# A change to a kernel

A Trainium2 kernel in raw Bass. Each change is traced through the code before it is run; then its result is given, and at the end why.

## The inputs

From the reference program:

~~~python
kernel_name = 'mk_gnn_ffn_d1_gnn_r8_321a0a'
~~~

The reference program's inputs, by name, type and shape:

~~~text
x: float32 [6250, 512]
src: int32 [106250]
dst: int32 [106250]
L0_gnn_W_self: float32 [512, 512]
L0_gnn_b_self: float32 [512]
L0_gnn_W_neigh: float32 [512, 512]
L0_gnn_gamma: float32 [512]
L0_gnn_beta: float32 [512]
L0_gnn_alpha: float32 []
L0_ffn_gate_weight: float32 [16, 512]
L0_ffn_w1: float32 [16, 256, 512]
L0_ffn_w2: float32 [16, 512, 256]
~~~

## The kernel

This version passes the check below. Parts that the changes do not touch are left out, as marked.

~~~python
import concourse.bass as bass
from concourse import mybir
from contextlib import ExitStack
P = 128
N, D, EXPERTS, FF = 6250, 512, 16, 256
EDGES = 106250
CHUNKS = D // P
TILES = -(-N // P)
TAIL = N - (TILES - 1) * P
HALF = 4
UNROLL = 2 * HALF
ROUNDS = (TILES - 1) // UNROLL
GT = 4
GE_EDGES = GT * P
GROUPS = -(-EDGES // GE_EDGES)
GROUP_CHUNKS = -(-GROUPS // P)
STEPS = GROUPS + TILES
GRING = 4
BODY = 4
STEP_ROUNDS = STEPS // BODY
STEP_REST = STEPS - BODY * STEP_ROUNDS
HOTS = BODY
SLOTS = -(-2 * N // P) + EXPERTS
RING = 3
CAP = (TILES + 1) * P
DUMMY = EXPERTS * CAP
SCALE = 1024.0
TOP = 2.0 ** 13
EPS = 1e-5
CREDIT = UNROLL
assert STEP_REST <= 2 and STEP_ROUNDS > TILES and TILES == UNROLL * ROUNDS + 1 and SLOTS % RING == 0
def ready(i):
    return CREDIT + i + 1
def reuse(i, ring):
    return CREDIT - ring + i + 1
def masks(q, n):
    return HALF * q + n
class Count:
    def __init__(self, eng, sem, start):
        self.eng, self.sem, self.start, self.n = eng, sem, start, 0
    def link(self, ins):
        ins.then_inc(self.sem, 1)
        self.n += 1
        self.eng.wait_ge(self.sem, self.start + self.n)
class Part:
    def __init__(self, q, par, n=HALF, rows=P):
        self.q, self.par, self.n, self.rows = q, par, n, rows
    def tile(self, b):
        return HALF * self.q + b
def build(nc, x, src, dst, w_self, b_self, w_neigh, gamma, beta, alpha, gate_t, w1_t, w2_t, out):
    f32, f16, bf16, i32 = mybir.dt.float32, mybir.dt.float16, mybir.dt.bfloat16, mybir.dt.int32
    ALU = mybir.AluOpType
    ACT = mybir.ActivationFunctionType
    X = mybir.AxisListType.X
    ds = bass.ds
    ctx = ExitStack()
    with ctx:
        def sem(name):
            return ctx.enter_context(nc.semaphore(name))
        def sems(name, n):
            return [sem(f"{name}{i}") for i in range(n)]
        def sb(name, shape, dt=f32):
            return ctx.enter_context(nc.sbuf_tensor(name, shape, dt))
        table = nc.dram_tensor("table", [N, 2 * D], f16).ap()
        self_d = nc.dram_tensor("self_d", [TILES * P, D], f32).ap()
        resid_d = nc.dram_tensor("resid_d", [TILES * P, D], f32).ap()
        bucket = nc.dram_tensor("bucket", [DUMMY + P, 2 * D], f16).ap()
        w1_parts = nc.dram_tensor("w1_parts", [EXPERTS * P, CHUNKS * 2 * FF], f16).ap()
        agg = sb("agg", [P, TILES, D + 1])
        wparts = sb("wparts", [P, 2, 2, CHUNKS, D], f16)
        wsp, wnp = wparts[:, 0, :, :, :], wparts[:, 1, :, :, :]
        gwp = sb("gwp", [P, 2, CHUNKS, EXPERTS], f16)
        gammab = sb("gammab", [P, D])
        betab = sb("betab", [P, D])
# ... lines 75 to 80 left out
        before = sb("before", [P, EXPERTS + 1])
# ... lines 82 to 105 left out
        WORK = 18320
        work = sb("work", [P, WORK])
        place = [0]
        def cut(words, start=None):
            if start is not None:
                place[0] = start
            a = place[0]
            place[0] += words
            assert place[0] <= WORK, place[0]
            return work[:, a:a + words]
# ... lines 116 to 118 left out
        TABLES = GROUPS * GT + (STEPS + 2) * GT + 3 * STEPS + GROUP_CHUNKS * P
        idx_all = cut(GROUPS * GT, WORK - TABLES).bitcast(i32)
        dstrel = cut((STEPS + 2) * GT)
        jrow, slotrow, readyrow = (cut(STEPS).bitcast(i32) for _ in range(3))
        finrow = cut(GROUP_CHUNKS * P).bitcast(i32)
        scratch = agg[:, :, :].rearrange("p t n -> p (t n)")
        b_at = [0]
        def cut_b(words):
            b_at[0] += words
            return scratch[:, b_at[0] - words:b_at[0]]
# ... lines 129 to 142 left out
        DIRTY = -(-b_at[0] // (D + 1))
        gath = cut(GRING * GT * D, 0).bitcast(f16).rearrange("p (g w n) -> p g w n", g=GRING, w=GT)
        hot = cut(HOTS * GT * P // 2).bitcast(f16).rearrange("p (h w n) -> p h w n", h=HOTS, w=GT)
        cxp = cut(D).bitcast(f16)
        RAW_AT = UNROLL * D + HALF * D + UNROLL * D
        assert place[0] <= RAW_AT
        wst = cut((2 * D + EXPERTS) * CHUNKS, RAW_AT)
        ws, wn, gw = (wst[:, a * CHUNKS:b * CHUNKS].rearrange("p (c n) -> p c n", c=CHUNKS)
                      for a, b in ((0, D), (D, 2 * D), (2 * D, 2 * D + EXPERTS)))
        bself = cut(D)
        assert place[0] <= WORK - TABLES
        place[0] = RAW_AT
        cxt = cut(D).bitcast(f16).rearrange("p (a c n) -> p a c n", a=2, c=CHUNKS)
        cs = cut(D)
        stage = cut(CHUNKS * FF).rearrange("p (c n) -> p c n", c=CHUNKS)
        staged = cut(CHUNKS * FF).bitcast(f16).rearrange("p (c a n) -> p c a n", c=CHUNKS, a=2)
        cr = cut(D)
        assert place[0] <= RAW_AT + (2 * D + EXPERTS) * CHUNKS
        D_AT = WORK - 11130
        scaled = cut(2 * D, D_AT).rearrange("p (b n) -> p b n", b=2)
        aggt = cut(2 * D).bitcast(f16).rearrange("p (b a c n) -> p b a c n", b=2, a=2, c=CHUNKS)
        sbuf = cut(2 * D).rearrange("p (b n) -> p b n", b=2)
        rbuf = cut(2 * D).rearrange("p (b n) -> p b n", b=2)
        below = cut(2 * D).rearrange("p (b n) -> p b n", b=2)
        x2f = cut(2 * D).rearrange("p (b n) -> p b n", b=2)
        x2 = cut(HALF * D).bitcast(f16).rearrange("p (b n) -> p b n", b=HALF)
        x2t = cut(2 * D).bitcast(f16).rearrange("p (b a c n) -> p b a c n", b=2, a=2, c=CHUNKS)
        GE = HALF * EXPERTS
        def small():
            return cut(GE).rearrange("p (b e) -> p b e", b=HALF)
# ... lines 173 to 177 left out
        run = cut((HALF + 1) * EXPERTS // 2).bitcast(bf16).rearrange("p (b e) -> p b e", b=HALF + 1)
        w1 = cut(CHUNKS * EXPERTS * FF, 0).bitcast(f16).rearrange("p (e c a n) -> p e c a n", e=EXPERTS, c=CHUNKS, a=2)
        W1E = CHUNKS * FF
        EARLY = D_AT // W1E
        hid = cut(RING * FF).rearrange("p (b n) -> p b n", b=RING)
# ... lines 183 to 185 left out
        xf = old[:, 0:RING * 2 * D].rearrange("p (b n) -> p b n", b=RING)
        xft = old[:, RING * 2 * D:2 * RING * 2 * D].rearrange("p (b a c n) -> p b a c n", b=RING, a=2, c=CHUNKS)
        rowk = sb("rowk", [1, SLOTS], i32)
        expk = sb("expk", [1, SLOTS], i32)
# ... lines 190 to 199 left out
        STACKED = TILES * 8 * EXPERTS
        stack = old[:, 0:STACKED].bitcast(bf16).rearrange("p (t n) -> p t n", t=TILES)
        after = old[:, STACKED:STACKED + 4 * 448].bitcast(f32)
# ... lines 203 to 208 left out
        ps = ctx.enter_context(nc.psum_tensor("ps", [P, 8, 512], f32))
        def bank16(b, dt=f16):
            return ps[:, b, :].bitcast(dt)
# ... lines 212 to 218 left out
        v_ld, v_max, v_hi, v_lo, v_st = [sem(f"v_{n}") for n in ("ld", "max", "hi", "lo", "st")]
        c_g = sems("c_g", GRING * GT)
        c_step, c_sum, c_hot, c_ready, c_free = [sem(f"c_{n}") for n in ("step", "sum", "hot", "ready", "free")]
        c_x, c_r, c_xp, c_t, c_xt, c_mm, c_s, c_rs, c_ss = [sem(f"c_{n}") for n in ("x", "r", "xp", "t", "xt", "mm", "s", "rs", "ss")]
        d_s, d_r = sems("d_s", 2), sems("d_r", 2)
        d_inv, d_sc, d_t, d_hi, d_lo, d_mm, d_h = [sem(f"d_{n}") for n in ("inv", "sc", "t", "hi", "lo", "mm", "h")]
# ... lines 225 to 232 left out
        f_t, f_xt, f_mm, f_hid, f_hot, f_acc, f_end = [sem(f"f_{n}") for n in
                                                      ("t", "xt", "mm", "hid", "hot", "acc", "end")]
        g_w2 = sems("g_w2", 4)
        g_mean, g_tr, g_trs, g_diag, g_y, g_ys, g_rep, g_yst = [sem(f"g_{n}") for n in
# ... lines 237 to 240 left out
        def rounds(eng, body):
            with eng.Fori(0, ROUNDS) as it:
                body(it, UNROLL, P)
            body(ROUNDS, 1, TAIL)
        def halves(it, n, rows):
            return [Part(2 * it + h, h, min(HALF, n - h * HALF), rows) for h in range(-(-n // HALF))]
        LAST = 2 * ROUNDS
        def pipeline(eng, step):
            tail = Part(LAST, 0, 1, TAIL)
            step(Part(0, 0), None, None)
            step(Part(1, 1), Part(0, 0), None)
            with eng.Fori(0, ROUNDS - 1) as it:
                step(Part(2 * it + 2, 0), Part(2 * it + 1, 1), Part(2 * it, 0))
                step(Part(2 * it + 3, 1), Part(2 * it + 2, 0), Part(2 * it + 1, 1))
            step(tail, Part(LAST - 1, 1), Part(LAST - 2, 0))
            step(None, tail, Part(LAST - 1, 1))
            step(None, None, tail)
        def beside(eng, body):
            with eng.Fori(0, EXPERTS) as it:
                body(it, P, "max")
            with eng.Fori(EXPERTS, 2 * EXPERTS) as it:
                body(it, P, "split")
            with eng.Fori(2 * EXPERTS, TILES - 1) as it:
                body(it, P, None)
            body(TILES - 1, TAIL, None)
            with eng.Fori(TILES, STEP_ROUNDS) as it:
                body(it, 0, None)
            body(STEP_ROUNDS, 0, None, STEP_REST)
        def chunks16(a, rows):
            return a.rearrange("p (a c n) -> p a c n", a=2, c=CHUNKS)[:, :, :, 0:rows]
        block = ctx.enter_context(nc.Block())
        @block.sync
        def _(sp):
# ... lines 274 to 287 left out
            def load_x(it, b, rows):
                i = UNROLL * it + b
                sp.wait_ge(a_norm, reuse(i, UNROLL))
                sp.dma_start(xin[0:rows, b, :], x[ds(i * P, rows), :]).then_inc(a_x[b], 16)
            def store_table(it, b, rows):
                i = UNROLL * it + b
                sp.wait_ge(a_lo, ready(i))
                sp.dma_start(table[ds(i * P, rows), :], tb[0:rows, b, :]).then_inc(a_st[b], 16)
# ... lines 296 to 316 left out
            def arrived(g):
                for w in range(GT):
                    sp.wait_ge(c_g[g % GRING * GT + w], 16 * (g // GRING + 1))
                sp.sem_inc(c_ready, 1)
            sp.wait_ge(b_row, 1)
# ... lines 322 to 333 left out
            def load_w1(lo, hi):
                for e in range(lo, hi):
                    sp.dma_start(w1[:, e, :, :, :].rearrange("p c a n -> p (c a n)"), w1_parts[e * P:(e + 1) * P, :]).then_inc(e_w1, 16)
            def load_d(nxt, cur, prev):
                if nxt:
                    for b in range(nxt.n):
                        i = nxt.tile(b)
                        sp.wait_ge(d_h, reuse(i, 2))
                        sp.dma_start(sbuf[0:nxt.rows, b % 2, :], self_d[ds(i * P, nxt.rows), :]).then_inc(d_s[b % 2], 16)
                        if cur and b < cur.n:
                            load_r(cur, b)
                    if cur is None and prev is None:
                        load_w1(0, EARLY)
                elif cur:
                    load_r(cur, 0)
            def load_r(part, b):
                i = part.tile(b)
                sp.wait_ge(d_x1, reuse(i, 2))
                sp.dma_start(rbuf[0:part.rows, b % 2, :], resid_d[ds(i * P, part.rows), :]).then_inc(d_r[b % 2], 16)
            def load_step(nxt, cur, prev):
                load_d(nxt, cur, prev)
                if nxt and cur:
                    for b in range(nxt.n, cur.n):
                        load_r(cur, b)
# ... lines 358 to 379 left out
            def store_out(it, n, rows):
                for b in range(n):
                    i = UNROLL * it + b
                    sp.wait_ge(g_x, ready(i))
                    sp.dma_start(out[ds(i * P, rows), :], agg[0:rows, ds(i, 1), 0:D]).then_inc(g_out, 16)
# ... lines 385 to 387 left out
        def _(pool):
# ... lines 389 to 420 left out
            def low(it, n, rows):
                for b in range(n):
                    i = UNROLL * it + b
                    pool.wait_ge(a_norm, ready(i))
                    pool.tensor_tensor(tb[0:rows, b, D:2 * D], xs[0:rows, b % HALF, :], tb[0:rows, b, 0:D],
                                       ALU.subtract).then_inc(a_lo, 1)
# ... lines 427 to 430 left out
            for g in range(GROUPS):
                if g >= GRING:
                    pool.wait_ge(c_free, g - GRING + 1)
                for w in range(GT):
                    t = GT * g + w
                    pool.indirect_dma_start(
                        out=gath[:, g % GRING, w, :], out_offset=None, in_=table[:, :],
                        in_offset=bass.IndirectOffsetOnAxis(ap=idx_all[:, t:t + 1], axis=0)).then_inc(c_g[g % GRING * GT + w], 16)
            share = P // (2 * HALF)
            for n, done in enumerate(d_sc1 + d_sc2):
                pool.dma_start(bucket[DUMMY + n * share:DUMMY + (n + 1) * share, :],
                               zero[n * share:(n + 1) * share, :].bitcast(f16)).then_inc(done, 16)
            def route(nxt, cur, prev):
                if nxt:
                    r = slice(0, nxt.rows)
                    for b in range(nxt.n):
                        i = nxt.tile(b)
# ... lines 448 to 451 left out
                    for b in range(nxt.n):
                        i = nxt.tile(b)
# ... lines 454 to 466 left out
                if cur:
                    for b in range(cur.n):
                        i = cur.tile(b)
# ... lines 470 to 481 left out
        def _(act):
# ... lines 483 to 486 left out
            def norm(it, n, rows):
                for part in halves(it, n, rows):
                    act.wait_ge(a_stat, part.q + 1)
                    for m in range(part.n):
                        b = part.par * HALF + m
                        i = part.tile(m)
                        act.wait_ge(a_x[b], 16 * (it + 1))
                        act.wait_ge(a_lo, reuse(i, HALF))
                        act.activation(xs[0:rows, m, :], xin[0:rows, b, :], ACT.Identity,
                                       bias=gb[0:rows, 0, b:b + 1], scale=gs[0:rows, 0, b:b + 1])
                        act.wait_ge(a_st[b], 16 * (it + 1))
                        act.activation(tb[0:rows, b, 0:D], xin[0:rows, b, :], ACT.Identity,
                                       bias=gb[0:rows, 0, b:b + 1], scale=gs[0:rows, 0, b:b + 1]).then_inc(a_norm, 1)
            rounds(act, norm)
            act.wait_ge(b_done, 1)
            def side(it, rows, w1_turn, n=BODY):
                if w1_turn == "max":
                    act.wait_ge(v_max, it + 1)
                    act.dma_start(stage[:, :, :], w1_t[:, ds(it * FF, FF)].rearrange("(c p) n -> p c n", p=P)).then_inc(v_ld, 16)
                elif w1_turn == "split":
                    act.wait_ge(v_max, EXPERTS + 1)
                    act.wait_ge(v_lo, it - EXPERTS + 1)
                    act.dma_start(stage[:, :, :], w1_t[:, ds((it - EXPERTS) * FF, FF)].rearrange("(c p) n -> p c n", p=P)
                                  ).then_inc(v_ld, 16)
                if not rows:
                    return
                i = it
                act.wait_ge(c_t, i + 1)
                act.dma_start(cxp[0:rows, :], table[ds(i * P, rows), :]).then_inc(c_xp, 16)
                act.wait_ge(c_rs, 16 * (i + 1))
                act.dma_start(cr[0:rows, :], x[ds(i * P, rows), :]).then_inc(c_x, 16)
                if w1_turn == "split":
                    act.wait_ge(w_scale, 2)
                    act.wait_ge(v_ld, 16 * (it + 1))
                    act.wait_ge(v_st, 16 * (it - EXPERTS + 1))
                    act.activation(staged[:, :, 0, :], stage[:, :, :], ACT.Copy, scale=wscale[:, 3:4]).then_inc(v_hi, 1)
                act.wait_ge(c_t, i + 2)
                act.wait_ge(c_mm, i + 1)
                act.copy(cxt[:, :, :, 0:rows], chunks16(bank16(4), rows)).then_inc(c_xt, 1)
                act.wait_ge(c_x, 16 * (i + 1))
                act.nop(nofuse=True)
                act.activation(cr[0:rows, :], cr[0:rows, :], ACT.Identity, bias=nmr[0:rows, ds(i, 1)],
                               scale=rstd1[0:rows, ds(i, 1)]).then_inc(c_r, 1)
                if w1_turn == "split":
                    act.wait_ge(v_lo, it - EXPERTS + 2)
                    act.dma_start(w1_parts[ds((it - EXPERTS) * P, P), :], staged[:, :, :, :].rearrange("p c a n -> p (c a n)")
                                  ).then_inc(v_st, 16)
                act.wait_ge(c_r, i + 1)
                act.dma_start(resid_d[ds(i * P, rows), :], cr[0:rows, :]).then_inc(c_rs, 16)
                act.wait_ge(c_s, i + 2)
                act.dma_start(self_d[ds(i * P, rows), :], cs[0:rows, :]).then_inc(c_ss, 16)
            act.wait_ge(w_scale, 1)
            act.activation(wsp[:, 0, :, :], ws[:, :, :], ACT.Copy, scale=wscale[:, 0:1])
            act.activation(wnp[:, 0, :, :], wn[:, :, :], ACT.Copy, scale=wscale[:, 1:2])
            act.activation(gwp[:, 0, :, :], gw[:, :, :], ACT.Copy, scale=wscale[:, 2:3]).then_inc(w_hi, 1)
            act.wait_ge(w_lo, 1)
            for b in range(UNROLL):
                act.wait_ge(a_st[b], 16 * (1 + ROUNDS + (b == 0)))
            beside(act, side)
            act.wait_ge(d_inv, 1)
            def dense(nxt, cur, prev):
                def scale(b):
                    i, r = nxt.tile(b), slice(0, nxt.rows)
                    act.wait_ge(d_t, reuse(i, 2))
                    act.nop(nofuse=True)
                    act.activation(scaled[r, b % 2, :].unsqueeze(1), agg[r, ds(i, 1), 0:D], ACT.Copy,
                                   scale=inv[r, ds(i, 1)]).then_inc(d_sc, 1)
                def high(b):
                    i = nxt.tile(b)
                    act.wait_ge(d_t, ready(i))
                    act.wait_ge(d_mm, reuse(i, 2))
                    act.copy(aggt[:, b % 2, 0, :, 0:nxt.rows],
                             ps[:, b % 2, :].rearrange("p (c n) -> p c n", c=CHUNKS)[:, :, 0:nxt.rows]).then_inc(d_hi, 1)
                def leaky(b):
                    i, r = cur.tile(b), slice(0, cur.rows)
                    slot = agg[r, ds(i, 1), 0:D]
                    act.wait_ge(d_bt, ready(i))
                    act.wait_ge(d_x1, reuse(i, 2))
                    act.nop(nofuse=True)
                    act.activation(below[r, b % 2, :].unsqueeze(1), slot, ACT.Relu, scale=-1.0).then_inc(d_pr, 1)
                if nxt:
                    scale(0)
                    for b in range(nxt.n):
                        if b + 1 < nxt.n:
                            scale(b + 1)
                        high(b)
                        if cur and b < cur.n:
                            leaky(b)
                if cur:
                    for b in range(nxt.n if nxt else 0, cur.n):
                        leaky(b)
                if nxt:
                    act.wait_ge(d_stat, nxt.q + 1)
                    act.nop(nofuse=True)
                    for b in range(nxt.n):
                        i, r, c = nxt.tile(b), slice(0, nxt.rows), b
                        slot = agg[r, ds(i, 1), 0:D]
                        act.activation(slot, slot, ACT.Identity, bias=gb[r, nxt.par, c:c + 1],
                                       scale=gs[r, nxt.par, c:c + 1]).then_inc(d_hn, 1)
                if cur:
                    if not nxt:
                        act.wait_ge(d_stat, cur.q + 2)
                        act.nop(nofuse=True)
                    r = slice(0, cur.rows)
                    def norm2(b):
                        i, c = cur.tile(b), HALF + b
                        act.wait_ge(d_x2l, reuse(i, 2))
                        act.wait_ge(d_sc1[b], 16 * (cur.q + 1))
                        act.wait_ge(d_sc2[b], 16 * (cur.q + 1))
                        act.nop(nofuse=True)
                        slot = agg[r, ds(i, 1), 0:D]
                        act.activation(x2f[r, b % 2, :].unsqueeze(1), slot, ACT.Identity,
                                       bias=gb[r, 1 - cur.par, c:c + 1], scale=gs[r, 1 - cur.par, c:c + 1])
                        act.activation(x2[r, b, 0:D].unsqueeze(1), slot, ACT.Identity,
                                       bias=gb[r, 1 - cur.par, c:c + 1], scale=gs[r, 1 - cur.par, c:c + 1]).then_inc(d_x2, 1)
                    def move_x2(b):
                        i = cur.tile(b)
                        act.wait_ge(d_t2, ready(i))
                        act.wait_ge(d_lg, reuse(i, 2))
                        act.copy(x2t[:, b % 2, :, :, 0:cur.rows], chunks16(bank16(4 + b % 2), cur.rows)).then_inc(d_xt, 1)
                    for b in range(cur.n):
                        norm2(b)
                        if b > 1:
                            move_x2(b - 2)
                    for b in range(max(cur.n - 2, 0), cur.n):
                        move_x2(b)
            pipeline(act, dense)
            act.wait_ge(g_ex, 1)
            act.activation(top[:, 1, :], top[:, 1, :], ACT.Exp, scale=wscale[:, 6:7]).then_inc(g_exd, 1)
            with act.Fori(0, SLOTS // RING) as it:
                for b in range(RING):
                    k = RING * it + b
                    act.wait_ge(f_mm, RING + k + 1)
                    act.wait_ge(f_acc, k + 1)
                    act.activation(hid[:, b, :], ps[:, 3 + b, 0:FF], ACT.Silu, scale=wscale[:, 7:8]).then_inc(f_hid, 1)
            act.wait_ge(g_tr, 1)
            act.copy(es2[:, 0:2 * EXPERTS], ps[:, 7, 0:2 * EXPERTS]).then_inc(g_trs, 1)
            def mix(it, n, rows):
                for b in range(n):
                    i = UNROLL * it + b
                    act.wait_ge(g_rt, ready(i))
                    act.wait_ge(g_o, reuse(i, 2))
                    act.copy(mixt[:, b % 2, 0:rows], ps[:, 1 + b % 2, 0:rows]).then_inc(g_rts, 1)
            rounds(act, mix)
        @block.tensor
        def _(pe):
            for s in (d_t, d_mm, d_t2, d_lg, g_rt, g_o):
                pe.sem_inc(s, CREDIT)
            pe.sem_inc(c_step, HOTS)
            pe.sem_inc(c_t, 1)
            pe.sem_inc(c_mm, 1)
            pe.sem_inc(f_mm, RING)
            pe.sem_inc(f_t, RING)
            pe.sem_inc(f_acc, RING)
            NJ = TILES - 1
            pe.wait_ge(s_const, 2)
            pe.wait_ge(b_cmp, 1)
            for c in range(GROUP_CHUNKS):
                last = pe.matmul(ps[0:NJ, 6, 0:1], passed[:, c, :], ones[:, 0:1], start=c == 0,
                                 stop=c == GROUP_CHUNKS - 1)
            last.then_inc(b_cnt, 1)
            for c in range(GROUP_CHUNKS):
                for w in range(GT):
                    last = pe.transpose(ps[:, c, w * P:(w + 1) * P], srcf[:, c, w * P:(w + 1) * P], ident[:, :])
            last.then_inc(b_idx, 1)
            pe.wait_ge(b_later, 1)
            pe.matmul(ps[:, 7, 0:STEPS], ones[0:NJ, :], later[0:NJ, :], start=True, stop=True).then_inc(b_jb, 1)
            pe.wait_ge(b_hit, 1)
            for w in range(GT):
                for c in range(GROUP_CHUNKS):
                    last = pe.matmul(ps[:, 2 + w, 0:STEPS], dstf[:, c, w * P:(w + 1) * P], hit[:, c, :],
                                     start=c == 0, stop=c == GROUP_CHUNKS - 1)
            last.then_inc(b_rel, 1)
            pe.wait_ge(b_fin, 1)
            for c in range(GROUP_CHUNKS):
                last = pe.matmul(ps[0:1, 6, c * P:(c + 1) * P], fin[:, c:c + 1], ident[:, :], start=True, stop=True)
            last.then_inc(b_row, 1)
            def powers(n, cols, turns):
                pe.wait_ge(w_max, turns)
                pe.transpose(ps[0:n, 6, 0:P], cols, ident[:, :]).then_inc(w_tr, 1)
                pe.wait_ge(w_diag, turns)
                pe.matmul(ps[:, 6, 256:256 + 2 * n], ones[0:n, :], wpow[0:n, 4:4 + 2 * n], start=True, stop=True).then_inc(w_bc, 1)
            powers(3, wmax[:, 0:3], 1)
            pe.wait_ge(b_done, 1)
            def split_mm(to, left, right, n):
                last = None
                for c in range(n):
                    for a, w in ((0, 0), (0, 1), (1, 0)):
                        last = pe.matmul(to, left(a, c), right(w, c), start=c == 0 and a == 0 and w == 0,
                                         stop=c == n - 1 and a == 1)
                return last
            def step(it, s):
                k = BODY * it + s
                r = 2 * (s % 2)
                at = pe.value_load(slotrow[0:1, ds(k, 1)], min_val=0, max_val=GRING - 1)
                here = pe.value_load(readyrow[0:1, ds(k, 1)], min_val=1, max_val=GROUPS)
                pe.wait_ge(c_hot, k + 1)
                pe.wait_ge(c_sum, k + 1)
                pe.wait_ge(c_ready, here)
                for w in range(GT):
                    oh = hot[:, s, w, :]
                    for half in range(2):
                        pe.matmul(ps[:, r, :].unsqueeze(1), oh, gath[:, ds(at, 1), w, half * D:(half + 1) * D],
                                  start=w == 0 and half == 0, stop=w == GT - 1 and half == 1)
                for w in range(GT):
                    last = pe.matmul(ps[:, r + 1, 0:1], hot[:, s, w, :], onesh[:, :], start=w == 0, stop=w == GT - 1)
                last.then_inc(c_step, 1)
            def side_turn(i, rows):
                pe.wait_ge(c_xp, 16 * (i + 1))
                pe.wait_ge(c_xt, i + 1)
                for k in range(2 * CHUNKS):
                    last = pe.transpose(bank16(4)[:, k * P:k * P + rows], cxp[0:rows, k * P:(k + 1) * P], identh[0:rows, 0:rows])
                last.then_inc(c_t, 1)
            def side_project(i, rows):
                pe.wait_ge(c_xt, i + 2)
                pe.wait_ge(c_s, i + 1)
                split_mm(ps[0:rows, 5, :], lambda a, c: cxt[:, a, c, 0:rows], lambda w, c: wsp[:, w, c, :],
                         CHUNKS).then_inc(c_mm, 1)
            def body(it, rows, w1_turn, n=BODY):
                for s in range(n):
                    step(it, s)
                    if rows and s == 1:
                        side_turn(it, rows)
                    if rows and s == 2:
                        side_project(it, rows)
            pe.wait_ge(w_lo, 1)
            with pe.Fori(0, EXPERTS) as it:
                body(it, P, "max")
            powers(1, wmax[:, 2:3], 2)
            with pe.Fori(EXPERTS, TILES - 1) as it:
                body(it, P, None)
            body(TILES - 1, TAIL, None)
            with pe.Fori(TILES, STEP_ROUNDS) as it:
                body(it, 0, None)
            body(STEP_ROUNDS, 0, None, STEP_REST)
            pe.wait_ge(d_inv, 1)
            def dense(nxt, cur, prev):
                def turn_agg(b):
                    i, r = nxt.tile(b), nxt.rows
                    pe.wait_ge(d_sc, ready(i))
                    pe.wait_ge(d_lo, reuse(i, 2))
                    for c in range(CHUNKS):
                        last = pe.transpose(ps[:, b % 2, c * P:c * P + r], scaled[0:r, b % 2, c * P:(c + 1) * P],
                                            ident[0:r, 0:r])
                    last.then_inc(d_t, 1)
                def project(b):
                    i, r = nxt.tile(b), nxt.rows
                    pe.wait_ge(d_lo, ready(i))
                    pe.wait_ge(d_h, reuse(i, 2))
                    split_mm(ps[0:r, 2 + b % 2, :], lambda a, c: aggt[:, b % 2, a, c, 0:r], lambda w, c: wnp[:, w, c, :],
                             CHUNKS).then_inc(d_mm, 1)
                def turn_x2(b):
                    i, r = cur.tile(b), cur.rows
                    pe.wait_ge(d_x2l, ready(i))
                    pe.wait_ge(d_xt, reuse(i, 2))
                    for k in range(2 * CHUNKS):
                        last = pe.transpose(bank16(4 + b % 2)[:, k * P:k * P + r], x2[0:r, b, k * P:(k + 1) * P],
                                            identh[0:r, 0:r])
                    last.then_inc(d_t2, 1)
                def gate(b):
                    i, r = cur.tile(b), cur.rows
                    pe.wait_ge(d_xt, ready(i))
                    at = (cur.par * HALF + b) * EXPERTS
                    split_mm(ps[0:r, 6, at:at + EXPERTS], lambda a, c: x2t[:, b % 2, a, c, 0:r],
                             lambda w, c: gwp[:, w, c, :], CHUNKS).then_inc(d_lg, 1)
                if nxt:
                    turn_agg(0)
                    for b in range(nxt.n):
                        if b + 1 < nxt.n:
                            turn_agg(b + 1)
                        project(b)
                if prev:
                    pe.wait_ge(d_mask, masks(prev.q, prev.n))
                    n, r = prev.n, prev.rows
                    pe.matmul(ps[0:r, 7, 0:n * EXPERTS], before16[0:r, 0:r], mask[0:r, 0:n, :].rearrange("p b e -> p (b e)"),
                              start=True, stop=False)
                    pe.matmul(ps[0:r, 7, 0:n * EXPERTS], ones16[:, 0:r], run[:, 0:n, :].rearrange("p b e -> p (b e)"),
                              start=False, stop=True).then_inc(d_pos, 1)
                if cur:
                    turn_x2(0)
                    for b in range(cur.n):
                        if b + 1 < cur.n:
                            turn_x2(b + 1)
                        gate(b)
            pipeline(pe, dense)
            pe.wait_ge(d_row, LAST + 1)
            pe.matmul(ps[0:EXPERTS, 6, 0:1], run[:, 0, :], ones16[:, 0:1], start=True, stop=True)
            pe.matmul(ps[0:1, 7, 0:EXPERTS], ones16[:, 0:1], run[:, 0, :], start=True, stop=True).then_inc(e_cnt, 1)
            pe.wait_ge(e_n, 1)
            pe.matmul(ps[0:EXPERTS + 1, 6, 1:2], before[0:EXPERTS, :], es[0:EXPERTS, 1:2], start=True, stop=True)
            pe.matmul(ps[0:EXPERTS + 1, 7, 0:1], shift[:, :], es[0:EXPERTS, 1:2], start=True, stop=True).then_inc(e_base, 1)
            pe.wait_ge(e_reach, 1)
            pe.matmul(ps[:, 0, 0:SLOTS], ones[0:EXPERTS + 1, :], reach[:, :], start=True, stop=True)
            pe.matmul(ps[0:1, 1, 0:SLOTS], es[0:EXPERTS + 1, 3:4], reach[:, :], start=True, stop=True).then_inc(e_list, 1)
            pe.wait_ge(e_w1, 16 * EXPERTS)
            pe.wait_ge(e_done, 1)
            def turn(it, b):
                k = RING * it + b
                pe.wait_ge(f_x[b], 16 * (it + 1))
                pe.wait_ge(f_xt, k + 1)
                for j in range(2 * CHUNKS):
                    last = pe.transpose(bank16(b)[:, j * P:(j + 1) * P], xf[:, b, j * P:(j + 1) * P], identh[:, :])
                last.then_inc(f_t, 1)
            def hidden(it, b):
                k = RING * it + b
                e = pe.value_load(expk[0:1, ds(k, 1)], min_val=0, max_val=EXPERTS - 1)
                pe.wait_ge(f_xt, RING + k + 1)
                pe.wait_ge(f_hid, k + 1)
                split_mm(ps[:, 3 + b, 0:FF].unsqueeze(1), lambda a, c: xft[:, b, a, c, :], lambda w, c: w1[:, ds(e, 1), c, w, :],
                         CHUNKS).then_inc(f_mm, 1)
            def collect(it, b):
                k = RING * it + b
                pe.wait_ge(f_hid, RING + k + 1)
                pe.wait_ge(f_hot, k + 1)
                pe.matmul(ps[0:EXPERTS, 6, 0:FF], hotk[:, b, :], hid[:, b, :], start=False, stop=False,
                          skip_group_check=True).then_inc(f_acc, 1)
            pe.matmul(ps[0:EXPERTS, 6, 0:FF], zero[:, 0:EXPERTS], zero[:, 0:FF], start=True, stop=False, skip_group_check=True)
            with pe.Fori(0, SLOTS // RING) as it:
                for b in range(RING):
                    turn(it, b)
                    if b:
                        hidden(it, b - 1)
                    if b > 1:
                        collect(it, b - 2)
                hidden(it, RING - 1)
                collect(it, RING - 2)
                collect(it, RING - 1)
            pe.matmul(ps[0:EXPERTS, 6, 0:FF], zero[:, 0:EXPERTS], zero[:, 0:FF], start=False, stop=True,
                      skip_group_check=True).then_inc(f_end, 1)
            pe.wait_ge(g_mean, 1)
            for c in range(FF // P):
                last = pe.transpose(ps[:, 7, c * EXPERTS:(c + 1) * EXPERTS], mean[0:EXPERTS, c * P:(c + 1) * P],
                                    ident[0:EXPERTS, 0:EXPERTS])
            last.then_inc(g_tr, 1)
            pe.wait_ge(g_diag, 1)
            for e in range(EXPERTS):
                if e % 4 == 0:
                    pe.wait_ge(g_w2[e // 4], 16 * 4)
                for c in range(FF // P):
                    last = pe.matmul(ps[0:EXPERTS, 0, :], diag[:, c, e, :], w2[:, e, c, :],
                                     start=e == 0 and c == 0, stop=e == EXPERTS - 1 and c == FF // P - 1)
            last.then_inc(g_y, 1)
            pe.wait_ge(g_ys, 1)
            pe.matmul(ps[:, 5, :], rep[0:EXPERTS, :], y16[0:EXPERTS, :], start=True, stop=True).then_inc(g_rep, 1)
            pe.wait_ge(g_yst, 1)
            def mix(it, n, rows):
                def turn_weights(b):
                    i = UNROLL * it + b
                    pe.wait_ge(g_rts, reuse(i, 2))
                    pe.matmul(ps[:, 1 + b % 2, 0:rows].unsqueeze(1), stack[0:rows, ds(i, 1), :], identb[0:rows, 0:rows],
                              start=True, stop=True).then_inc(g_rt, 1)
                def combine(b):
                    i = UNROLL * it + b
                    pe.wait_ge(g_rts, ready(i))
                    pe.wait_ge(g_x, reuse(i, 2))
                    pe.matmul(ps[0:rows, 3 + b % 2, :], mixt[:, b % 2, 0:rows], ystack[:, :],
                              start=True, stop=True).then_inc(g_o, 1)
                turn_weights(0)
                for b in range(n):
                    if b + 1 < n:
                        turn_weights(b + 1)
                    combine(b)
            rounds(pe, mix)
        @block.vector
        def _(dve):
            for s in (d_lo, d_h, d_lk, d_x1, g_x):
                dve.sem_inc(s, CREDIT)
            dve.sem_inc(c_sum, 2)
            dve.sem_inc(c_s, 1)
            dve.sem_inc(v_max, 1)
            dve.sem_inc(v_lo, 1)
            dve.sem_inc(f_xt, RING)
            ln = Count(dve, v_link, 0)
            NJ = TILES - 1
            dve.wait_ge(s_edge, 16 * 8)
            dve.tensor_copy(srcf[:, :, :], srci[:, :, :])
            ln.link(dve.tensor_copy(dstf[:, :, :], dsti[:, :, :]))
            ln.link(dve.tensor_reduce(most[:, :], dstf[:, :, :], X, ALU.max))
            dve.wait_ge(s_const, 1)
            LASTC = slice(GROUP_CHUNKS - 1, GROUP_CHUNKS)
            ln.link(dve.tensor_scalar(turn[:, :], iota_p[:, LASTC], float(GROUPS), 1e6, ALU.is_ge, ALU.mult))
            ln.link(dve.tensor_tensor(most[:, LASTC], most[:, LASTC], turn[:, :], ALU.add))
            dve.tensor_tensor(passed[:, :, :], bounds[:, :].unsqueeze(1).to_broadcast([P, GROUP_CHUNKS, NJ]),
                              most[:, :].unsqueeze(2).to_broadcast([P, GROUP_CHUNKS, NJ]), ALU.is_gt).then_inc(b_cmp, 1)
            dve.wait_ge(b_cnt, 1)
            ln.link(dve.tensor_tensor(turn[0:NJ, :], ps[0:NJ, 6, 0:1], iota_p[0:NJ, 0:1], ALU.add))
            dve.tensor_scalar(later[0:NJ, :], kvals[0:NJ, :], turn[0:NJ, :], None, ALU.is_gt).then_inc(b_later, 1)
            dve.wait_ge(b_idx, 1)
            for c in range(GROUP_CHUNKS):
                n = min(P, GROUPS - c * P)
                dve.tensor_copy(idx_all[:, c * GE_EDGES:c * GE_EDGES + n * GT].rearrange("p (g w) -> p w g", w=GT),
                                ps[:, c, :].rearrange("p (w g) -> p w g", w=GT)[:, :, 0:n])
            dve.wait_ge(b_jb, 1)
            ln.link(dve.tensor_copy(jall[:, :], ps[:, 7, 0:STEPS]))
            dve.tensor_copy(jrow[0:1, :], jall[0:1, :])
            ln.link(dve.tensor_tensor(tall[:, :], kvals[:, :], jall[:, :], ALU.subtract))
            for c in range(GROUP_CHUNKS):
                last = dve.tensor_scalar(hit[:, c, :], tall[:, :], iota_p[:, c:c + 1], None, ALU.is_equal)
            last.then_inc(b_hit, 1)
            for c in range(GROUP_CHUNKS):
                last = dve.tensor_scalar(upto[:, c, :], tall[:, :], iota_p[:, c:c + 1], None, ALU.is_le)
            ln.link(last)
            dve.tensor_reduce(fin[:, :], upto[:, :, :], X, ALU.add).then_inc(b_fin, 1)
            ln.link(dve.tensor_copy(tint[0:1, :], tall[0:1, :]))
            dve.tensor_scalar(slotrow[0:1, :], tint[0:1, :], GRING - 1, None, ALU.bitwise_and)
            dve.tensor_scalar(readyrow[0:1, :], tall[0:1, :], float(GROUPS - 1), 1.0, ALU.min, ALU.add)
            dve.memset(dstrel[:, STEPS * GT:(STEPS + 2) * GT], 0.0)
            dve.wait_ge(b_rel, 1)
            ln.link(dve.scalar_tensor_tensor(dstrel[:, 0:STEPS * GT].rearrange("p (k w) -> p w k", w=GT),
                                             jall[:, :].unsqueeze(1).to_broadcast([P, GT, STEPS]), -float(P),
                                             ps[:, 2:2 + GT, 0:STEPS], ALU.mult, ALU.add))
            dve.wait_ge(b_row, 1)
            ln.link(dve.tensor_scalar(finrow[0:1, :], ps[0:1, 6, 0:GROUP_CHUNKS * P], float(HOTS), None, ALU.add))
# ... lines 900 to 902 left out
            MAGIC = 0x5f3759df
            CHAIN = 12
            def rstd_chain(ln, cols):
                v, g, f = var[:, 0:cols], guess[:, 0:cols], fix[:, 0:cols]
                ln.link(dve.tensor_scalar(f.bitcast(i32), v.bitcast(i32), 1, None, ALU.logical_shift_right))
                ln.link(dve.tensor_scalar(g.bitcast(i32), f.bitcast(i32), -1.0, float(MAGIC), ALU.mult, ALU.add))
                for _ in range(3):
                    ln.link(dve.tensor_tensor(f, g, g, ALU.mult))
                    ln.link(dve.scalar_tensor_tensor(f, f, -0.5, v, ALU.mult, ALU.mult))
                    ln.link(dve.scalar_tensor_tensor(g, f, 1.5, g, ALU.add, ALU.mult))
            A_LINKS = 2 + 11 + 2
# ... lines 914 to 963 left out
            dve.wait_ge(w_hi, 1)
            for k, (raw, parts) in enumerate(((ws, wsp), (wn, wnp), (gw, gwp))):
                last = dve.scalar_tensor_tensor(parts[:, 1, :, :], raw[:, :, :], wscale[:, k:k + 1], parts[:, 0, :, :],
                                                ALU.mult, ALU.subtract)
# ... lines 968 to 972 left out
            def one_hots(k, slot):
                dve.wait_ge(c_step, k + 1)
                dve.tensor_tensor(hot[:, slot, :, :], iota_row[:, :].unsqueeze(1).to_broadcast([P, GT, P]),
                                  dstrel[:, ds(GT * k, GT)].unsqueeze(2).to_broadcast([P, GT, P]),
                                  ALU.is_equal).then_inc(c_hot, 1)
            def add_step(it, s):
                k = BODY * it + s
                j = dve.value_load(jrow[0:1, ds(k, 1)], min_val=0, max_val=TILES - 1)
                dve.wait_ge(c_step, HOTS + k + 1)
                dve.wait_ge(c_sum, 2 + k)
                r = 2 * (s % 2)
                dve.tensor_tensor(agg[:, ds(j, 1), :], agg[:, ds(j, 1), :],
                                  ps[:, r:r + 2, :].rearrange("p a n -> p (a n)")[:, 0:D + 1].unsqueeze(1),
                                  ALU.add).then_inc(c_sum, 1)
# ... lines 987 to 1001 left out
            def body(it, rows, w1_turn, n=BODY):
                for s in range(n):
                    if n == BODY:
                        one_hots(BODY * it + s + 2, (s + 2) % HOTS)
                    add_step(it, s)
                    side(it, rows, w1_turn, s)
# ... lines 1008 to 1033 left out
            CHAIN_LINKS, ROUTE_LINKS = 15, 17
            def dense(nxt, cur, prev):
                def low(b):
                    i, r = nxt.tile(b), nxt.rows
                    dve.wait_ge(d_hi, ready(i))
                    dve.tensor_tensor(aggt[:, b % 2, 1, :, 0:r],
                                      ps[:, b % 2, :].rearrange("p (c n) -> p c n", c=CHUNKS)[:, :, 0:r],
                                      aggt[:, b % 2, 0, :, 0:r], ALU.subtract).then_inc(d_lo, 1)
                def add_self(b):
                    i, r = nxt.tile(b), slice(0, nxt.rows)
                    dve.wait_ge(d_mm, ready(i))
                    dve.wait_ge(d_s[b % 2], 16 * (2 * nxt.q + b // 2 + 1))
                    dve.scalar_tensor_tensor(agg[r, ds(i, 1), 0:D], ps[r, 2 + b % 2, :].unsqueeze(1), wscale[r, 5:6],
                                             sbuf[r, b % 2, :].unsqueeze(1), ALU.mult, ALU.add).then_inc(d_h, 1)
                def stats_h(b):
                    i, r = nxt.tile(b), slice(0, nxt.rows)
                    dve.wait_ge(d_h, ready(i))
                    dve.nop(nofuse=True)
                    return dve.bn_stats(stats[r, b, :], agg[r, ds(i, 1), 0:D])
                def add_residual(b):
                    i, r = cur.tile(b), slice(0, cur.rows)
                    slot = agg[r, ds(i, 1), 0:D]
                    dve.wait_ge(d_pr, ready(i))
                    dve.wait_ge(d_r[b % 2], 16 * (2 * cur.q + b // 2 + 1))
                    part = rbuf[r, b % 2, :]
                    dve.scalar_tensor_tensor(part, below[r, b % 2, :], minus_alpha[r, :], part, ALU.mult, ALU.add).then_inc(d_lk, 1)
                    dve.wait_ge(d_lk, ready(i))
                    dve.scalar_tensor_tensor(slot, slot, 0.0, part.unsqueeze(1), ALU.max, ALU.add).then_inc(d_x1, 1)
                def stats_x1(b):
                    i, r = cur.tile(b), slice(0, cur.rows)
                    dve.wait_ge(d_x1, ready(i))
                    dve.nop(nofuse=True)
                    return dve.bn_stats(stats[r, HALF + b, :], agg[r, ds(i, 1), 0:D])
# ... lines 1067 to 1104 left out
                dve.wait_ge(d_lg, ready(prev.tile(n - 1)))
# ... lines 1106 to 1225 left out
            def mix(it, n, rows):
                for b in range(n):
                    i = UNROLL * it + b
                    slot = agg[0:rows, ds(i, 1), 0:D]
                    dve.wait_ge(g_o, ready(i))
                    dve.tensor_tensor(slot, slot, ps[0:rows, 3 + b % 2, :].unsqueeze(1), ALU.add).then_inc(g_x, 1)
            rounds(dve, mix)
def kernel(x, src, dst, L0_gnn_W_self, L0_gnn_b_self, L0_gnn_W_neigh, L0_gnn_gamma, L0_gnn_beta, L0_gnn_alpha,
# ... lines 1234 to 1248 left out
    args = [nc.dram_tensor(n, a.shape, mybir.dt.from_np(a.dtype), kind="ExternalInput").ap() for n, a in arrays.items()]
    args.append(nc.dram_tensor("out_x", (N, D), mybir.dt.float32, kind="ExternalOutput").ap())
# ... lines 1251 to 1254 left out
~~~

## The check

Each version is built for the chip and then run in the instruction-level simulator with its race detector on. The run must end, and the outputs must be finite and agree with the reference within bounds. A version can fail by a data race, a semaphore race, a deadlock, NaN or inf, wrong values, a read of memory that it has not written, or a refusal by the build. The simulator fills memory that was never written with NaN and refuses most reads of bytes that still belong to an earlier tile.

## Change 1, to the kernel above

~~~diff
--- before.py
+++ after.py
@@ -691,6 +691,8 @@
                 for w in range(GT):
                     last = pe.matmul(ps[:, r + 1, 0:1], hot[:, s, w, :], onesh[:, :], start=w == 0, stop=w == GT - 1)
                 last.then_inc(c_step, 1)
+                for n in range(6):
+                    pe.matmul(ps[:, 7, :], hot[:, s, n % GT, :], wsp[:, n % 2, 0, :], start=True, stop=True)
             def side_turn(i, rows):
                 pe.wait_ge(c_xp, 16 * (i + 1))
                 pe.wait_ge(c_xt, i + 1)
~~~

### Trace

1. There is one hunk, in the tensor engine's `step`. After `last.then_inc(c_step, 1)` it adds six matmuls, each writing all of PSUM bank 7 (`ps[:, 7, :]`). The stationary operand is `hot[:, s, n % GT, :]` (w = 0,1,2,3,0,1) and the moving operand is `wsp[:, n % 2, 0, :]`. None increments a semaphore, and no wait is added.

2. Are the operands legal? `hot[...]` is [128,128] f16. `wsp` is `wparts[:, 0, :, :, :]`, so `wsp[:, a, 0, :]` is [128,512] f16. The output is 512 fp32, or 2048 bytes, exactly one bank. Each matmul has `start=True, stop=True`, so nothing accumulates. The shapes close.

3. Is `wsp` written first? ACT writes part 0 and then increments `w_hi`. DVE waits `w_hi` and writes `parts[:, 1, :, :]`. The tensor engine passes `pe.wait_ge(w_lo, 1)` before its first `body`. The line raising `w_lo` is left out. `wparts` is its own tensor, outside `work`, so later layouts in `work` do not land on it.

4. Is bank 7 free? Its earlier use is `ps[:, 7, 0:STEPS]`, read by `ln.link(dve.tensor_copy(jall...` . DVE raises `b_hit` after that linked copy, and the tensor engine waits `b_hit` long before `step`. During the loop the printed uses are banks 0 to 3 for steps, 4 and 5 for the side work, and 6 in `powers`. The next printed use is the `d_pos` pair in `dense`, on the same engine with `start=True` first; the Trainium skill's tensor engine page says matmuls start and complete in program order. Bank 7 closes on the printed lines; DVE `side` is left out in part.

5. Can DVE overwrite `hot` while the new matmuls read it, inside the loop? `c_step` starts at HOTS = 4. `one_hots(k+4)` itself waits only for `k + 5`, which step k's increment meets before its six new matmuls finish. But DVE reaches it at step k+2, after `add_step` of k+1 waited for `HOTS + k + 2`, the increment of step k+1. For k = 0: `one_hots(4, 0)` follows the wait for 6, raised by step 1's last matmul, which completes after step 0's extras. For k = 100: slot 0 is rewritten for 104 after the wait for 106. For k = 253: `one_hots(257, 1)` is issued at step 255, after `add_step` of 254 waited for 259. Each rewrite is ordered by that one-step lag.

6. What follows the last step's extras? GROUPS = 208, TILES = 49, STEPS = 257, STEP_ROUNDS = 64 and STEP_REST = 1. Step 256 runs with s = 0, so its extras read `hot` slot 0, and n = 0 and n = 4 read w = 0. No step 257 exists to supply the lag. The next tensor line is `pe.wait_ge(d_inv, 1)`, which signals nothing.

7. Who next writes those bytes? `gath` takes 4·4·512 = 8192 words from 0, and `hot` follows at word 8192; slot 0 spans 8192 to 8447, with w = 0 in 8192 to 8255. D_AT = 18320 − 11130 = 7190, and `scaled` takes 1024 words, 7190 to 8213. Its buffer b = 1 is 7702 to 8213. So columns 490 to 511 of `scaled` buffer 1 lie on words 8192 to 8213, within `hot` slot 0, w = 0.

8. Is that write held back? ACT waits `d_inv`, then runs `scale(0)` and `scale(1)` before `high(0)`. `scale(1)` waits `d_t` for reuse(1, 2) = 8 − 2 + 2 = 8, met by the initial CREDIT. So it needs no transpose from the new phase. The `d_inv` producer is left out, but whatever it waits on, the tensor block is printed: its last increment before `pe.wait_ge(d_inv, 1)` is `c_step` of step 256, and that precedes the six extras. No chain from the extras to ACT's write can exist.

9. Other late overlaps: `aggt` starts at 8214 and also covers `hot`, but `high` waits `d_t` of a transpose issued after the extras, which orders it. `load_w1(0, EARLY)` covers 7·1024 = 7168 words, below `hot`. Only `scale(1)` is exposed.

10. Forecast: the extras of step 256 read `hot` slot 0 with nothing ordering ACT's `scale(1)` write to the same 22 words after them. The extras' result is discarded, so values should stay right, and no wait was added to hang. A detector working from ordering should report a data race; the remaining doubt is that the extras may have finished in time on the simulated schedule.

Verdict before the run: it fails with a data race (chance of passing: 10 in 100).

### Result

The version failed with a data race.

~~~text
RaceCondition: Single-core race (core 0)
WRITE(work) without proper synchronization with prior op READ(work) which is PE instruction #5630, but this WRITE is only synchronized with PE instructions through #5625.
Prior Instruction I-10168 :  PE Matmult out=[dt.float32@ps_set+3584:[[4096, 128], [1, 512]]] in=[dt.float16@wparts_set:[[8192, 128], [1, 512]], dt.float16@work_set+16384:[[36640, 128], [1, 128]]] start_tensor_calc=True stop_tensor_calc=True tile_size=(128, 128) tile_position=(0, 0) 
Current Instruction I-7740 : ACT Activation out=[dt.float32@work_set+7702:[[18320, 128], [1, 512]]] in=[dt.float32@agg_set+513:[[25137, 128], [1, 512]], 0, dt.float32@inv_set+1:[[49, 128], [1, 1]], 0] func=ActivationFunctionType.Copy  update:S[d_sc]++1
~~~

## Trying a fix

Step 8 found it: PE #5630 is step 256's extra n = 4 (`work_set+16384` f16, word 8192), and ACT's `scale(1)` write from word 7702 is ordered only through #5625, the `c_step` matmul. The last extra must carry that increment.

~~~diff
--- before.py
+++ after.py
@@ -691,7 +691,7 @@
                 for w in range(GT):
                     last = pe.matmul(ps[:, r + 1, 0:1], hot[:, s, w, :], onesh[:, :], start=w == 0, stop=w == GT - 1)
+                for n in range(6):
+                    last = pe.matmul(ps[:, 7, :], hot[:, s, n % GT, :], wsp[:, n % 2, 0, :], start=True, stop=True)
                 last.then_inc(c_step, 1)
-                for n in range(6):
-                    pe.matmul(ps[:, 7, :], hot[:, s, n % GT, :], wsp[:, n % 2, 0, :], start=True, stop=True)
             def side_turn(i, rows):
                 pe.wait_ge(c_xp, 16 * (i + 1))
~~~

The order that reached ACT through #5625 now runs through the last extra, #5631, so the read of word 8192 precedes `scale(1)`. Each step still raises `c_step` once, so every count holds; matmuls complete in order, so the sums in banks 0 to 3 stay covered. No wait is added and no cycle appears. A use of bank 7 in a left-out line is the remaining, small risk. Chance of passing: 94 in 100.

The patched version passed the check.

The patched version passed: the last extra now carries step 256's signal, which cures the fault and keeps all six matmuls. "must carry that increment" is too strong: the extras could also stand before the count matmuls. At every step DVE's `add_step` now waits for the extras too, an overlap given up although the message faults only the last step. The lines that raise `d_inv` are left out; that ACT's write follows the `c_step` matmul of step 256 rests on the message, which counts it as ordered through #5625. The patched version was not run on a chip.

## Why change 1 failed

The rule comes from the message: a write must be synchronized with the prior reads of its bytes. An increment covers its own matmul and the earlier ones on that engine, not those issued after it. In the kernel before the change, the matmuls that read `hot` all stood at or before the one that raises `c_step`, so the last step's signal covered them.

On a chip (not run) the race could only corrupt extras' products in bank 7, and the next printed use there begins with `start=True`. By the printed lines only the checker objects.

The trace in hindsight. The forecast was right. Step 6 decided it, finding that step 256's extras follow its last signal; steps 7 and 8 gave the exact words and the `scale(1)` write. Step 9's "Only `scale(1)` is exposed" holds among the printed writers. Steps 3 and 4 leaned on the left-out `w_lo` increment and part of DVE `side`; the patched version still reads `wsp` and writes bank 7, which supports both in the simulator. Step 3's clause covers only later layouts in `work`; whether others land on `wparts` is not shown by the printed lines: `old`, on which `xf`, `xft` and `stack` lie, is defined in a left-out line. Step 10's doubt about the schedule is settled by the report.

To carry over. When instructions are added after the one that carries the last semaphore increment of a loop, no signal covers them until that engine's next increment: the next iteration's inside the loop, and after the final iteration perhaps one that comes too late. Check both cases: find who next writes the bytes they read, or touches the bytes they write, also through buffers laid over the same memory, and whether its waits can be met without that later increment, for example by initial credits alone.
